# A change to a kernel

A Trainium2 kernel in raw Bass. Each change is traced through the code before it is run; then its result is given, and at the end why.

## The inputs

From the reference program:

~~~python
kernel_name = 'mk_adaln_d1_jaxref_r8_88c12a'
_drawn_inputs = setup_inputs
def setup_inputs(seed: int=0):
    np.random.seed(seed)
    _w = jnp.asarray
    def _L0_attn_setup():
        import math
        import jax, jax.numpy as jnp
        import numpy as np
        B, T, D = (2, 256, 256)
        NH, NKV = (32, 8)
        HD = D // NH
        key = jax.random.key(seed)
        kx, kq, kk, kv, ko = jax.random.split(key, 5)
        s = 1.0 / math.sqrt(D)
        return {'x': jax.random.normal(kx, (B, T, D), dtype=jnp.float32), 'wq': jax.random.normal(kq, (D, NH * HD), dtype=jnp.float32) * s, 'wk': jax.random.normal(kk, (D, NKV * HD), dtype=jnp.float32) * s, 'wv': jax.random.normal(kv, (D, NKV * HD), dtype=jnp.float32) * s, 'wo': jax.random.normal(ko, (NH * HD, D), dtype=jnp.float32) * s}
    _L0_attn_in = _L0_attn_setup()
    def _L0_ffn_setup():
        import jax, jax.numpy as jnp
        import numpy as np
        TOP_K = 4
        key = jax.random.key(seed)
        ks = jax.random.split(key, 8)
        B, S, D, E, H, HS = (2, 256, 256, 16, 128, 512)
        scaled = lambda k, shape, fan: jax.random.normal(k, shape, jnp.float32) * fan ** (-0.5)
        return {'x': jax.random.normal(ks[0], (B, S, D), jnp.float32), 'w_router': scaled(ks[1], (D, E), D), 'we1': scaled(ks[2], (E, D, H), D), 'we3': scaled(ks[3], (E, D, H), D), 'we2': scaled(ks[4], (E, H, D), H), 'ws1': scaled(ks[5], (D, HS), D), 'ws3': scaled(ks[6], (D, HS), D), 'ws2': scaled(ks[7], (HS, D), HS)}
    _L0_ffn_in = _L0_ffn_setup()
    _L0_c = _w((lambda *s: np.random.randn(*s).astype(np.float32) * 0.05)(2, 256))
    _L0_wmod = _w((lambda *s: np.random.randn(*s).astype(np.float32) * 0.05)(256, 6 * 256) * 256 ** (-0.5))
    _d = {'L0_attn_x': _L0_attn_in['x'], 'L0_attn_wq': _L0_attn_in['wq'], 'L0_attn_wk': _L0_attn_in['wk'], 'L0_attn_wv': _L0_attn_in['wv'], 'L0_attn_wo': _L0_attn_in['wo'], 'L0_ffn_w_router': _L0_ffn_in['w_router'], 'L0_ffn_we1': _L0_ffn_in['we1'], 'L0_ffn_we3': _L0_ffn_in['we3'], 'L0_ffn_we2': _L0_ffn_in['we2'], 'L0_ffn_ws1': _L0_ffn_in['ws1'], 'L0_ffn_ws3': _L0_ffn_in['ws3'], 'L0_ffn_ws2': _L0_ffn_in['ws2'], 'L0_c': _L0_c, 'L0_wmod': _L0_wmod}
    _x0 = _d['L0_attn_x']
    _d['L0_attn_x'] = jax.random.normal(jax.random.fold_in(jax.random.key(seed), 1), (2, 1024, 256), dtype=_x0.dtype)
    del _x0
    return _d
def setup_inputs(seed=0):
    import zlib
    import numpy as np
    out = dict(_drawn_inputs(seed))
    spreads = {}
    factors = {}
    for name, (base, spread) in spreads.items():
        noise = np.random.default_rng([zlib.crc32(name.encode()), seed]).standard_normal(out[name].shape)
        drawn = base * np.exp(spread * noise) if base else spread * noise
        out[name] = jnp.asarray(drawn.astype(out[name].dtype))
    for name, factor in factors.items():
        out[name] = (out[name] * factor).astype(out[name].dtype)
    return out
~~~

## The kernel

This version passes the check below. Parts that the changes do not touch are left out, as marked.

~~~python
from contextlib import ExitStack
import concourse.bass as bass
from concourse import mybir
F32 = mybir.dt.float32
F32R = mybir.dt.float32r
BF16 = mybir.dt.bfloat16
U32 = mybir.dt.uint32
ALU = mybir.AluOpType
ACT = mybir.ActivationFunctionType
AX = mybir.AxisListType
P = 128
B, T, D = 2, 1024, 256
NH, NKV, HD = 32, 8, 8
REP = NH // NKV
DC = D // P
TT = 512
TJ = TT // P
NT = B * T // P
GROUPS = B * NKV
TC = T // P
E, H, HS, TOPK = 16, 128, 512, 4
NE = E + HS // H
NEARLY = 8
NLATE = NE - NEARLY
WCOLS = DC * 2 * H + D
W13 = DC * 2 * H
EPS = 1e-5
# ... lines 28 to 37 left out
        n, key, part = i + 1, 0, 0
# ... lines 39 to 47 left out
UNITS = max_units()
# ... lines 49 to 55 left out
class Chain:
    def __init__(self, eng, sem, start):
        self.eng, self.sem, self.count, self.start = eng, sem, 0, start
    def link(self, ins):
        self.count += 1
        ins.then_inc(self.sem, 1)
        self.eng.wait_ge(self.sem, self.start + self.count)
def block_kernel(nc, x_in, wq_in, wk_in, wv_in, wo_in, wr_in, we1_in, we3_in, we2_in,
                 ws1_in, ws3_in, ws2_in, c_in, wmod_in, out):
    q_dram = nc.dram_tensor("q_parts", (2, GROUPS * REP * HD, T), F32, kind="Internal").ap()
    k_dram = nc.dram_tensor("k_parts", (2, GROUPS * HD, T), F32, kind="Internal").ap()
    y_dram = nc.dram_tensor("y_sums", (GROUPS, P, T), F32, kind="Internal").ap()
    r_dram = nc.dram_tensor("row_reciprocals", (B, NH, T), F32, kind="Internal").ap()
    x_view = x_in.rearrange("b (n p) d -> p (b n) d", p=P)
    out_view = out.rearrange("b (n p) d -> p (b n) d", p=P)
    whole = ExitStack()
    with whole:
        def sb(stack, name, shape, dt):
            return stack.enter_context(nc.sbuf_tensor(name, shape, dt))
        def sem(name):
            return whole.enter_context(nc.semaphore(name))
        psum = whole.enter_context(nc.psum_tensor("psum", [P, 8, 512], F32))
        bank = [psum[:, i, :] for i in range(8)]
        x_sb = sb(whole, "x_sb", [P, NT, D], F32)
        w_hi = sb(whole, "w_hi", [P, NEARLY, WCOLS], F32R)
        w_lo = sb(whole, "w_lo", [P, NEARLY, WCOLS], F32R)
        gate = sb(whole, "gate", [P, 2, B, D], F32)
        modc = sb(whole, "modc", [P, B, 2, DC, 2], F32)
        ident = sb(whole, "ident", [P, P], F32)
# ... lines 85 to 114 stand in the diff
        ka, kb = [[sb(attn, f"{n}{k}", [P, T], F32R) for k in range(2)] for n in ("ka", "kb")]
        v_all = sb(attn, "v_all", [P, GROUPS, TC, HD], F32)
        pro = ExitStack()
        wq_sb = sb(pro, "wq_sb", [P, DC, NH * HD], F32)
        wk_sb = sb(pro, "wk_sb", [P, DC, NKV * HD], F32)
        wv_sb = sb(pro, "wv_sb", [P, DC, NKV * HD], F32)
        wmod_sb = sb(pro, "wmod_sb", [P, DC, 6 * D], F32)
        c_sb = sb(pro, "c_sb", [P, DC, B], F32)
# ... lines 123 to 133 stand in the diff
        var1, sqrt1, xn1 = sem("var1_ready"), sem("sqrt1_done"), sem("xn1_ready")
# ... lines 135 to 144 stand in the diff
                sp.dma_start(c_sb[:, :, 0], c_in[0, :].rearrange("(c p) -> p c", p=P),
                             allow_slow_non_contiguous=True).then_inc(c_in_s, 16)
# ... lines 147 to 204 stand in the diff
                pe.wait_ge(wmod_s, 16)
# ... lines 206 to 215 stand in the diff
                        for kc in range(DC):
                            last = pe.matmul(bank[6 + g][:, b * D:(b + 1) * D], c_rep[:, kc, b, :],
# ... lines 218 to 300 stand in the diff
        v_aug = sb(core, "v_aug", [P, 2, TC, 32], F32)
        y_sb = sb(core, "y_sb", [P, 2, TT], F32)
        max_parts = sb(core, "max_parts", [P, REP, TC, PARTS], F32)
        neg_max = sb(core, "neg_max", [P, 2, REP * TC], F32)
        neg_max_f = sb(core, "neg_max_f", [P, REP * TC], F32)
        neg_max_t = sb(core, "neg_max_t", [2 * REP * TC, P], F32)
        w_raw = sb(core, "w_raw", [P, 2, WCOLS], F32)
        causal = sb(core, "causal", [P, P], BF16)
        ident4 = sb(core, "ident4", [P, REP, P], BF16)
        unit_bank, sum_bank = (4, 5, 6), 7
        qa_in, qb_in, raw_in = [[sem(f"{n}_{k}") for k in range(2)] for n in ("qa_loaded", "qb_loaded", "raw_loaded")]
        row_in, y_out = [[sem(f"{n}_{k}") for k in range(2)] for n in ("max_rows_loaded", "sums_out")]
        consts2, v_aug_s, parts_set = sem("consts2_ready"), sem("v_aug_ready"), sem("max_parts_set")
        unit_full, unit_free = sem("unit_full"), sem("unit_free")
        negm_done, negt_full, negt_done = sem("neg_max_done"), sem("neg_max_t_full"), sem("neg_max_t_done")
        st_full, p_full, p_masked, pv_done = sem("scores_full"), sem("probs_full"), sem("probs_masked"), sem("pv_done")
        y_done, hi2, lo2, d2 = sem("sums_copied"), sem("w_high_done"), sem("w_low_done"), sem("dve_chain2")
# ... lines 318 to 330 left out
        def load_expert(eng, raw, w1, w3, w2, loaded):
            cols = raw[:, 0:W13].rearrange("p (c w h) -> p c w h", c=DC, w=2)
# ... lines 333 to 352 left out
        with nc.Block() as block:
# ... lines 354 to 530 left out
            def _(dve):
                def unit(it, par, u):
# ... lines 533 to 535 left out
                    dve.tensor_reduce(out=max_parts[:, h0:h0 + nh, i, part],
                                      in_=bank[unit_bank[u % NB]][:, 0:nh * w].rearrange("p (k w) -> p k w", k=nh),
                                      axis=AX.X, op=ALU.max).then_inc(unit_free, 1)
                    if u == NU - 1:
                        dve.wait_ge(unit_free, NU * (group + 1))
                        wait_if(dve, negm_done, group)
                        chain = Chain(dve, d2, 2 * group)
                        chain.link(dve.tensor_reduce(out=neg_max_f[:], in_=max_parts[:].rearrange("p h i a -> p (h i) a"),
                                                     axis=AX.X, op=ALU.max, negate=True))
                        wait_if(dve, negt_full, group)
                        chain.link(dve.tensor_copy(neg_max[:, 0, :].bitcast(F32R), neg_max_f[:]))
                        dve.tensor_tensor(out=neg_max[:, 1, :].bitcast(F32R), in0=neg_max_f[:], in1=neg_max[:, 0, :],
                                          op=ALU.subtract).then_inc(negm_done, 1)
                def period(it, par, last=0, weights=True):
                    for s in range(NSTEP):
                        for at in ahead(it, par, s, last):
                            unit(*at)
                dve.memset(max_parts[:], LEAST).then_inc(parts_set, 1)
                for par in range(2):
                    dve.memset(kb[par][PROD:STACK, :].bitcast(F32), 1.0).then_inc(parts_set, 1)
                dve.wait_ge(parts_set, 3)
                for u in range(NU):
                    unit(0, 0, u)
                for u in range(AHEAD):
                    unit(0, 1, u)
                periods(dve, period)
        core.close()
        attn.close()
        moe = ExitStack()
        h2_hi = sb(moe, "h2_hi", [P, DC, B * T], F32R)
        h2_lo = sb(moe, "h2_lo", [P, DC, B * T], F32R)
        CWR = 3 * E
        cw_t = sb(moe, "cw_t", [CWR, B * T], BF16)
# ... lines 569 to 618 stand in the diff
                          allow_small_or_imprecise_dtypes=True).then_inc(consts3, 1)
                pool.memset(sel[:], 0.0).then_inc(consts3, 1)
                pool.wait_ge(consts3, 2)
                for part in range(3):
# ... lines 623 to 736 stand in the diff
        wl_raw = sb(moe, "wl_raw", [P, WCOLS], F32)
        mid = sb(moe, "mid", [P, 2, TT], F32)
        g_hi = sb(moe, "g_hi", [P, 2, TT], F32R)
        g_lo = sb(moe, "g_lo", [P, 2, TT], F32R)
        wl_in, wl_hi_s, wl_lo_s = sem("late_w_loaded"), sem("late_w_high"), sem("late_w_low")
        up_full, silu_done, mult_done, cw_full, cw_used = sem("up_full"), sem("silu_done"), sem("mult_done"), sem("cw_full"), sem("cw_used")
        ghi_done, glo_done, down_done = sem("g_high_done"), sem("g_low_done"), sem("down_done")
        y_read, fin_done, o_out, d4 = sem("y_read"), sem("out_ready"), sem("out_written"), sem("dve_chain4")
        def weights(e):
            return (w_hi[:, e, :], w_lo[:, e, :]) if e < NEARLY else (wl_hi[:, e - NEARLY, :], wl_lo[:, e - NEARLY, :])
        with nc.Block() as block:
            @block.sync
            def _(sp):
                for k in range(NLATE):
                    e = NEARLY + k
                    if k:
# ... lines 753 to 755 left out
                    else:
                        cols = slice((e - E) * H, (e - E + 1) * H)
                        load_expert(sp, wl_raw[:], ws1_in[:, cols], ws3_in[:, cols], ws2_in[cols, :], wl_in)
                with sp.Fori(0, B * T // TT) as t:
                    sp.wait_ge(fin_done, t + 2)
                    sp.dma_start(out_view[:, bass.ds(t * TJ, TJ), :], x_sb[:, bass.ds(t * TJ, TJ), :]).then_inc(o_out, 16)
# ... lines 762 to 880 left out
~~~

## The check

Each version is built for the chip and then run in the instruction-level simulator with its race detector on. The run must end, and the outputs must be finite and agree with the reference within bounds. A version can fail by a data race, a semaphore race, a deadlock, NaN or inf, wrong values, a read of memory that it has not written, or a refusal by the build. The simulator fills memory that was never written with NaN and refuses most reads of bytes that still belong to an earlier tile.

## Change 1, to the kernel above

~~~diff
--- before.py
+++ after.py
@@ -85,30 +85,30 @@
         ident_b = sb(whole, "ident_b", [P, P], BF16)
         wo_sb = sb(whole, "wo_sb", [P, DC, D], F32)
         wr_sb = sb(whole, "wr_sb", [P, DC, E], F32)
-        stats = sb(whole, "stats", [P, TJ, 6], F32)
-        mv = sb(whole, "mv", [P, TJ, 2], F32)
-        sd = sb(whole, "sd", [P, TJ], F32)
-        rstd = sb(whole, "rstd", [P, TJ], F32)
+        stats = sb(whole, "stats", [P, NT, 6], F32)
+        mv = sb(whole, "mv", [P, NT, 2], F32)
+        sd = sb(whole, "sd", [P, NT], F32)
+        rstd = sb(whole, "rstd", [P, NT], F32)
         def settled(eng):
             eng.sem_inc(passed, 1)
         passed = sem("passed")
-        def layer_norm(dve, link, sqrt_ready, sqrt_done, count, tile, xn):
+        def moments(dve, link, tile):
             settled(dve)
             for j in range(TJ):
-                ins = dve.bn_stats(stats[:, j, :], x_sb[:, tile + j, :])
-                if j == TJ - 1:
-                    link(ins)
+                ins = dve.bn_stats(stats[:, tile + j, :], x_sb[:, tile + j, :])
+            link(ins)
+        def deviations(dve, link, sqrt_ready, sqrt_done):
             settled(dve)
+            for j in range(NT):
+                ins = dve.bn_aggr(mv[:, j, :], stats[:, j, :])
+            link(ins)
+            dve.tensor_scalar(sd[:, :], mv[:, :, 1], EPS, None, ALU.add).then_inc(sqrt_ready, 1)
+            dve.wait_ge(sqrt_done, 1)
+            link(dve.reciprocal(rstd[:, :], sd[:, :]))
+        def normalise(dve, tile, xn):
             for j in range(TJ):
-                ins = dve.bn_aggr(mv[:, j, :], stats[:, j, :])
-                if j == TJ - 1:
-                    link(ins)
-            dve.tensor_scalar(sd[:, :], mv[:, :, 1], EPS, None, ALU.add).then_inc(sqrt_ready, 1)
-            dve.wait_ge(sqrt_done, count)
-            link(dve.reciprocal(rstd[:, :], sd[:, :]))
-            for j in range(TJ):
-                ins = dve.tensor_scalar(xn[:, j, :], x_sb[:, tile + j, :], mv[:, j, 0:1],
-                                        rstd[:, j:j + 1], ALU.subtract, ALU.mult)
+                ins = dve.tensor_scalar(xn[:, j, :], x_sb[:, tile + j, :], mv[:, tile + j, 0:1],
+                                        rstd[:, bass.ds(tile + j, 1)], ALU.subtract, ALU.mult)
             return ins
         attn = ExitStack()
         qa, qb = [[sb(attn, f"{n}{k}", [P, REP, T], F32R) for k in range(2)] for n in ("qa", "qb")]
@@ -123,11 +123,13 @@
         c_rep = sb(pro, "c_rep", [P, DC, B, P], F32)
         g_sign = sb(pro, "g_sign", [P, 2, B, D], F32)
         g_size = sb(pro, "g_size", [P, 2, B, D], F32)
-        xn = sb(pro, "xn", [P, TJ, D], F32)
-        h_t = sb(pro, "h_t", [P, DC, TT], F32)
-        q_parts = sb(pro, "q_parts_sb", [P, 2, DC, TT], F32)
-        k_parts = sb(pro, "k_parts_sb", [NKV * HD, 2, TT], F32)
-        c_in_s, wmod_s, x_s, wqkv_s = sem("c_loaded"), sem("wmod_loaded"), sem("x_loaded"), sem("wqkv_loaded")
+        xn = sb(pro, "xn", [P, 2, TJ, D], F32)
+        h_t = sb(pro, "h_t", [P, 2, DC, TT], F32)
+        w_hi_flat, w_lo_flat = [w[:].rearrange("p e n -> p (e n)") for w in (w_hi, w_lo)]
+        q_parts = w_hi_flat[:, 0:4 * DC * TT].rearrange("p (k a m t) -> p k a m t", k=2, a=2, m=DC)
+        k_parts = w_lo_flat[0:NKV * HD, 0:4 * TT].rearrange("p (k a t) -> p k a t", k=2, a=2)
+        c_in_s, wmod_s, wqkv_s = sem("c_loaded"), sem("wmod_loaded"), sem("wqkv_loaded")
+        x_s = [sem(f"x_loaded_{k}") for k in range(2)]
         consts_s, c_silu, c_repd = sem("consts_ready"), sem("c_silu"), sem("c_repeated")
         modc_mm, gate_mm, mod_done = sem("modc_mm"), sem("gate_mm"), sem("mod_done")
         d1 = sem("dve_chain1")
@@ -135,10 +137,11 @@
         xt_full, ht_ready = sem("xt_full"), sem("ht_ready")
         q_full, k_full, v_full = sem("q_full"), sem("k_full"), sem("v_full")
         hi_done, lo_done, v_done = sem("qk_high_done"), sem("qk_low_done"), sem("v_done")
-        q_out, k_out = sem("q_out"), sem("k_out")
+        qk_out = [sem(f"qk_out_{k}") for k in range(2)]
+        OUTS1 = 16 * (2 * DC + 2)
         zeros_s = sem("stacks_zeroed")
-        NLINK1 = 3
         MODCOLS = [1, 0, 4, 3]
+        QKV = DC + 1
         with nc.Block() as block:
             @block.sync
             def _(sp):
@@ -147,58 +150,55 @@
                 sp.dma_start(c_sb[:, :, 1], c_in[1, :].rearrange("(c p) -> p c", p=P),
                              allow_slow_non_contiguous=True).then_inc(c_in_s, 16)
                 for q in range(4):
-                    sp.dma_start(x_sb[:, q * TJ:(q + 1) * TJ, :], x_view[:, q * TJ:(q + 1) * TJ, :]).then_inc(x_s, 16)
+                    sp.dma_start(x_sb[:, q * TJ:(q + 1) * TJ, :], x_view[:, q * TJ:(q + 1) * TJ, :]).then_inc(x_s[q % 2], 16)
                 sp.dma_start(wq_sb[:], wq_in.rearrange("(c p) n -> p c n", p=P)).then_inc(wqkv_s, 16)
                 sp.dma_start(wk_sb[:], wk_in.rearrange("(c p) n -> p c n", p=P)).then_inc(wqkv_s, 16)
                 sp.dma_start(wv_sb[:], wv_in.rearrange("(c p) n -> p c n", p=P)).then_inc(wqkv_s, 16)
                 sp.dma_start(wo_sb[:], wo_in.rearrange("(c p) n -> p c n", p=P)).then_inc(wqkv_s, 16)
                 sp.dma_start(wr_sb[:], wr_in.rearrange("(c p) n -> p c n", p=P)).then_inc(wqkv_s, 16)
-                sp.sem_inc(q_out, 16)
-                sp.sem_inc(k_out, 16)
                 with sp.Fori(0, B) as b:
                     for half in range(2):
                         n = 2 * b + half + 1
                         toks = slice(half * TT, (half + 1) * TT)
-                        sp.wait_ge(lo_done, 3 * n + 1)
                         for m in range(DC):
+                            sp.wait_ge(lo_done, QKV * n + m + 1)
                             for part in range(2):
                                 sp.dma_start(q_dram[part, bass.ds(b * NH * HD + m * P, P), toks],
-                                             q_parts[:, part, m, :]).then_inc(q_out, 16)
+                                             q_parts[:, half, part, m, :].bitcast(F32)).then_inc(qk_out[half], 16)
+                        sp.wait_ge(lo_done, QKV * n + QKV)
                         for part in range(2):
                             sp.dma_start(k_dram[part, bass.ds(b * NKV * HD, NKV * HD), toks],
-                                         k_parts[:, part, :]).then_inc(k_out, 16)
-                sp.wait_ge(q_out, 16 + 16 * 16)
-                sp.wait_ge(k_out, 16 + 16 * 8)
+                                         k_parts[:, half, part, :].bitcast(F32)).then_inc(qk_out[half], 16)
+                for half in range(2):
+                    sp.wait_ge(qk_out[half], 16 + OUTS1 * B)
             @block.gpsimd
             def _(pool):
                 pool.dma_start(wmod_sb[:], wmod_in.rearrange("(c p) n -> p c n", p=P)).then_inc(wmod_s, 16)
                 pool.memset(ident[:], 0.0).then_inc(consts_s, 1)
                 pool.memset(ident_b[:], 0.0).then_inc(consts_s, 1)
-                for tile in ka + kb + qa + qb:
-                    pool.memset(tile[:].bitcast(F32), 0.0).then_inc(zeros_s, 1)
                 pool.wait_ge(consts_s, 2)
                 for m in (ident, ident_b):
                     pool.affine_select(out=m[:, :], in_=m[:, :], compare_op=ALU.not_equal, fill=1.0, base=0,
                                        pattern=[[-1, P]], channel_multiplier=1).then_inc(consts_s, 1)
+                for tile in ka + kb + qa + qb:
+                    pool.memset(tile[:].bitcast(F32), 0.0).then_inc(zeros_s, 1)
             @block.scalar
             def _(act):
+                for half in range(2):
+                    act.sem_inc(qk_out[half], 16)
                 act.wait_ge(c_in_s, 32)
                 act.activation(c_sb[:], c_sb[:], ACT.Silu).then_inc(c_silu, 1)
+                act.wait_ge(var1, 1)
+                act.activation(sd[:], sd[:], ACT.Sqrt).then_inc(sqrt1, 1)
                 with act.Fori(0, B) as b:
                     for half in range(2):
                         n = 2 * b + half + 1
-                        act.wait_ge(var1, n)
-                        act.activation(sd[:], sd[:], ACT.Sqrt).then_inc(sqrt1, 1)
+                        act.wait_ge(qk_out[half], OUTS1 * b + 16)
                         for m in range(DC):
-                            act.wait_ge(q_full, 2 * (n - 1) + m + 1)
-                            if m == 0:
-                                act.wait_ge(q_out, 64 * (n - 1) + 16)
-                            act.activation(q_parts[:, 0, m, :].bitcast(F32R), bank[2 + m][:], ACT.Copy)\
-                               .then_inc(hi_done, 1)
+                            act.wait_ge(q_full, DC * (n - 1) + m + 1)
+                            act.activation(q_parts[:, half, 0, m, :], bank[2 + m][:], ACT.Copy).then_inc(hi_done, 1)
                         act.wait_ge(k_full, n)
-                        act.wait_ge(k_out, 32 * (n - 1) + 16)
-                        act.activation(k_parts[:, 0, :].bitcast(F32R), bank[4][0:NKV * HD, :], ACT.Copy)\
-                           .then_inc(hi_done, 1)
+                        act.activation(k_parts[:, half, 0, :], bank[4][0:NKV * HD, :], ACT.Copy).then_inc(hi_done, 1)
             @block.tensor
             def _(pe):
                 pe.wait_ge(c_silu, 1)
@@ -206,10 +206,42 @@
                 for k, which in enumerate(MODCOLS):
                     for c in range(DC):
                         for kc in range(DC):
-                            last = pe.matmul(bank[0][:, (k * DC + c) * B:(k * DC + c + 1) * B],
+                            last = pe.matmul(bank[5][:, (k * DC + c) * B:(k * DC + c + 1) * B],
                                              wmod_sb[:, kc, which * D + c * P:which * D + (c + 1) * P],
                                              c_sb[:, kc, :], start=(kc == 0), stop=(kc == DC - 1))
                 last.then_inc(modc_mm, 1)
+                pe.wait_ge(consts_s, 4)
+                pe.wait_ge(wqkv_s, 16 * 5)
+                with pe.Fori(0, B) as b:
+                    for half in range(2):
+                        n = 2 * b + half + 1
+                        pe.wait_ge(xn1, n)
+                        for c in range(DC):
+                            for j in range(TJ):
+                                last = pe.transpose(bank[6 * half + c][:, j * P:(j + 1) * P],
+                                                    xn[:, half, j, c * P:(c + 1) * P], ident[:])
+                            last.then_inc(xt_full, 1)
+                    for half in range(2):
+                        n = 2 * b + half + 1
+                        pe.wait_ge(ht_ready, DC * n)
+                        for m in range(DC):
+                            pe.wait_ge(lo_done, QKV * (n - 1) + m + 1)
+                            for kc in range(DC):
+                                last = pe.matmul(bank[2 + m][:], wq_sb[:, kc, m * P:(m + 1) * P], h_t[:, half, kc, :],
+                                                 start=(kc == 0), stop=(kc == DC - 1))
+                            last.then_inc(q_full, 1)
+                        pe.wait_ge(lo_done, QKV * (n - 1) + QKV)
+                        for kc in range(DC):
+                            last = pe.matmul(bank[4][0:NKV * HD, :], wk_sb[:, kc, :], h_t[:, half, kc, :],
+                                             start=(kc == 0), stop=(kc == DC - 1))
+                        last.then_inc(k_full, 1)
+                        pe.wait_ge(v_done, n)
+                        for j in range(TJ):
+                            for kc in range(DC):
+                                last = pe.matmul(bank[5][:, j * NKV * HD:(j + 1) * NKV * HD],
+                                                 h_t[:, half, kc, j * P:(j + 1) * P], wv_sb[:, kc, :],
+                                                 start=(kc == 0), stop=(kc == DC - 1))
+                        last.then_inc(v_full, 1)
                 pe.wait_ge(c_repd, 1)
                 for g, which in enumerate((2, 5)):
                     for b in range(B):
@@ -218,83 +250,57 @@
                                              wmod_sb[:, kc, which * D:(which + 1) * D],
                                              start=(kc == 0), stop=(kc == DC - 1))
                 last.then_inc(gate_mm, 1)
-                pe.wait_ge(wqkv_s, 16 * 5)
-                pe.wait_ge(consts_s, 4)
-                pe.wait_ge(mod_done, 1)
-                with pe.Fori(0, B) as b:
-                    for half in range(2):
-                        n = 2 * b + half + 1
-                        pe.wait_ge(xn1, n)
-                        for c in range(DC):
-                            for j in range(TJ):
-                                last = pe.transpose(bank[c][:, j * P:(j + 1) * P], xn[:, j, c * P:(c + 1) * P],
-                                                    ident[:])
-                            last.then_inc(xt_full, 1)
-                        pe.wait_ge(ht_ready, 2 * n)
-                        pe.wait_ge(lo_done, 3 * (n - 1) + 1)
-                        for m in range(DC):
-                            for kc in range(DC):
-                                last = pe.matmul(bank[2 + m][:], wq_sb[:, kc, m * P:(m + 1) * P], h_t[:, kc, :],
-                                                 start=(kc == 0), stop=(kc == DC - 1))
-                            last.then_inc(q_full, 1)
-                        for kc in range(DC):
-                            last = pe.matmul(bank[4][0:NKV * HD, :], wk_sb[:, kc, :], h_t[:, kc, :],
-                                             start=(kc == 0), stop=(kc == DC - 1))
-                        last.then_inc(k_full, 1)
-                        pe.wait_ge(v_done, n)
-                        for j in range(TJ):
-                            for kc in range(DC):
-                                last = pe.matmul(bank[5][:, j * NKV * HD:(j + 1) * NKV * HD],
-                                                 h_t[:, kc, j * P:(j + 1) * P], wv_sb[:, kc, :],
-                                                 start=(kc == 0), stop=(kc == DC - 1))
-                        last.then_inc(v_full, 1)
             @block.vector
             def _(dve):
                 dve.sem_inc(v_done, 1)
-                dve.sem_inc(lo_done, 1)
+                dve.sem_inc(lo_done, QKV)
+                chain = Chain(dve, d1, 0)
+                for q in range(2 * B):
+                    dve.wait_ge(x_s[q % 2], 16 * (q // 2 + 1))
+                    moments(dve, chain.link, q * TJ)
                 dve.wait_ge(c_silu, 1)
                 dve.tensor_copy(c_rep[:], c_sb[:].unsqueeze(3).to_broadcast([P, DC, B, P])).then_inc(c_repd, 1)
-                setup = Chain(dve, d1, 0)
+                deviations(dve, chain.link, var1, sqrt1)
                 dve.wait_ge(modc_mm, 1)
                 for norm in range(2):
-                    cols = bank[0][:, 8 * norm:8 * norm + 8].rearrange("p (k c b) -> p b c k", k=2, c=DC)
+                    cols = bank[5][:, 8 * norm:8 * norm + 8].rearrange("p (k c b) -> p b c k", k=2, c=DC)
                     ins = dve.tensor_copy(modc[:, :, norm, :, :], cols)
-                setup.link(ins)
+                chain.link(ins)
                 dve.tensor_scalar(modc[:, :, :, :, 0], modc[:, :, :, :, 0], 1.0, None, ALU.add).then_inc(mod_done, 1)
-                dve.wait_ge(gate_mm, 1)
-                rows = psum[:, 6:8, :].rearrange("p g (b d) -> p g b d", b=B)
-                dve.tensor_scalar(g_sign[:], rows, 0.0, 2.0, ALU.is_ge, ALU.mult)
-                setup.link(dve.tensor_scalar(g_size[:], rows, -1.0, 0.25, ALU.mult, ALU.max))
-                setup.link(dve.tensor_tensor(out=g_size[:], in0=g_size[:], in1=rows, op=ALU.max))
-                for g in range(2):
-                    ins = dve.scalar_tensor_tensor(out=gate[:, g, :, :], in0=g_sign[:, g, :, :], scalar=-1.0,
-                                                   in1=g_size[:, g, :, :], op0=ALU.add, op1=ALU.mult)
-                setup.link(ins)
-                setup.link(dve.tensor_scalar(gate[:, 1, :, :], gate[:, 1, :, :], 1.0 / (TOPK + 1), None, ALU.mult))
                 dve.wait_ge(mod_done, 1)
-                dve.wait_ge(x_s, 64)
                 with dve.Fori(0, B) as b:
                     for half in range(2):
+                        normalise(dve, b * TC + half * TJ, xn[:, half]).then_inc(xn1, 1)
+                    for half in range(2):
                         n = 2 * b + half + 1
-                        chain = Chain(dve, d1, NLINK1 * (n - 1) + setup.count)
-                        layer_norm(dve, chain.link, var1, sqrt1, n, b * TC + half * TJ, xn).then_inc(xn1, 1)
-                        assert chain.count == NLINK1
                         for c in range(DC):
-                            dve.wait_ge(xt_full, 2 * (n - 1) + c + 1)
-                            dve.tensor_scalar(h_t[:, c, :], bank[c][:], modc[:, b, 0, c, 0:1],
+                            dve.wait_ge(xt_full, DC * (n - 1) + c + 1)
+                            dve.tensor_scalar(h_t[:, half, c, :], bank[6 * half + c][:], modc[:, b, 0, c, 0:1],
                                               modc[:, b, 0, c, 1:2], ALU.mult, ALU.add).then_inc(ht_ready, 1)
+                    for half in range(2):
+                        n = 2 * b + half + 1
                         for m in range(DC):
-                            dve.wait_ge(hi_done, 3 * (n - 1) + m + 1)
-                            dve.tensor_tensor(out=q_parts[:, 1, m, :].bitcast(F32R), in0=bank[2 + m][:],
-                                              in1=q_parts[:, 0, m, :], op=ALU.subtract).then_inc(lo_done, 1)
-                        dve.wait_ge(hi_done, 3 * n)
-                        dve.tensor_tensor(out=k_parts[:, 1, :].bitcast(F32R), in0=bank[4][0:NKV * HD, :],
-                                          in1=k_parts[:, 0, :], op=ALU.subtract).then_inc(lo_done, 1)
+                            dve.wait_ge(hi_done, QKV * (n - 1) + m + 1)
+                            dve.tensor_tensor(out=q_parts[:, half, 1, m, :], in0=bank[2 + m][:],
+                                              in1=q_parts[:, half, 0, m, :].bitcast(F32), op=ALU.subtract).then_inc(lo_done, 1)
+                        dve.wait_ge(hi_done, QKV * n)
+                        dve.tensor_tensor(out=k_parts[:, half, 1, :], in0=bank[4][0:NKV * HD, :],
+                                          in1=k_parts[:, half, 0, :].bitcast(F32), op=ALU.subtract).then_inc(lo_done, 1)
                         dve.wait_ge(v_full, n)
                         dve.tensor_copy(v_all[:, bass.ds(b * NKV, NKV), half * TJ:(half + 1) * TJ, :]
                                         .rearrange("p g j d -> p j g d"),
                                         bank[5][:, 0:TJ * NKV * HD].rearrange("p (j g d) -> p j g d", j=TJ, g=NKV))\
                            .then_inc(v_done, 1)
+                dve.wait_ge(gate_mm, 1)
+                rows = psum[:, 6:8, :].rearrange("p g (b d) -> p g b d", b=B)
+                dve.tensor_scalar(g_sign[:], rows, 0.0, 2.0, ALU.is_ge, ALU.mult)
+                chain.link(dve.tensor_scalar(g_size[:], rows, -1.0, 0.25, ALU.mult, ALU.max))
+                chain.link(dve.tensor_tensor(out=g_size[:], in0=g_size[:], in1=rows, op=ALU.max))
+                for g in range(2):
+                    ins = dve.scalar_tensor_tensor(out=gate[:, g, :, :], in0=g_sign[:, g, :, :], scalar=-1.0,
+                                                   in1=g_size[:, g, :, :], op0=ALU.add, op1=ALU.mult)
+                chain.link(ins)
+                dve.tensor_scalar(gate[:, 1, :, :], gate[:, 1, :, :], 1.0 / (TOPK + 1), None, ALU.mult)
         pro.close()
         core = ExitStack()
         probs = sb(core, "probs", [P, LAG + 1, REP, TT], F32)
@@ -569,50 +575,51 @@
         sel = sb(moe, "sel", [CWR, E, P], BF16)
         post = ExitStack()
         l_sb = sb(post, "l_sb", [P, B, T // 4], F32)
-        r_sb = sb(post, "r_sb", [P, B, T // 4], F32)
-        y_t = sb(post, "y_t", [P, DC, TT], F32)
-        r_t = sb(post, "r_t", [P, DC, TT], F32)
-        yn = sb(post, "yn", [P, DC, TT], F32)
+        y_t = sb(post, "y_t", [P, 2, DC, TT], F32)
+        r_t = sb(post, "r_t", [P, 2, DC, TT], F32)
         att = sb(post, "att", [P, TJ, D], F32)
-        xn2 = sb(post, "xn2", [P, TJ, D], F32)
-        h2 = sb(post, "h2", [P, DC, TT], F32)
+        xn2 = sb(post, "xn2", [P, 2, TJ, D], F32)
+        h2 = sb(post, "h2", [P, 2, DC, TT], F32)
         iota16 = sb(post, "iota16", [P, E], F32)
-        lg = sb(post, "lg", [P, TJ, E], F32)
-        lmax = sb(post, "lmax", [P, TJ], F32)
-        top = sb(post, "top", [P, TJ, 8], F32)
-        top_i = sb(post, "top_i", [P, TJ, 8], U32)
-        top_f = sb(post, "top_f", [P, TJ, 8], F32)
-        hit = sb(post, "hit", [P, TJ, TOPK, E], F32)
-        cw = sb(post, "cw", [P, TJ, E], F32)
-        cw_rest = sb(post, "cw_rest", [P, TJ, E], F32)
-        wsum = sb(post, "wsum", [P, TJ], F32)
-        cw_parts = sb(post, "cw_parts", [P, TJ, 3, E], BF16)
-        l_in, l_recip, r_out, y_in, yn_done = sem("l_loaded"), sem("l_reciprocal"), sem("r_out"), sem("y_loaded"), sem("yn_done")
-        att_full, att_read, var2, sqrt2, xn2_done = sem("att_full"), sem("att_read"), sem("var2_ready"), sem("sqrt2_done"), sem("xn2_done")
+        lg = sb(post, "lg", [P, NT, E], F32)
+        lmax = sb(post, "lmax", [P, NT], F32)
+        top = sb(post, "top", [P, NT, 8], F32)
+        top_i = sb(post, "top_i", [P, NT, 8], U32)
+        top_f = sb(post, "top_f", [P, NT, 8], F32)
+        hit = sb(post, "hit", [P, NT, TOPK, E], F32)
+        cw = sb(post, "cw", [P, NT, E], F32)
+        cw_rest = sb(post, "cw_rest", [P, NT, E], F32)
+        wsum = sb(post, "wsum", [P, NT], F32)
+        cw_parts = sb(post, "cw_parts", [P, NT, 3, E], BF16)
+        l_recip, r_out = sem("l_reciprocal"), sem("r_out")
+        l_in = [sem(f"l_loaded_{b}") for b in range(B)]
+        y_in = [sem(f"y_loaded_{k}") for k in range(2)]
+        yn_done, att_full, att_done = sem("yn_done"), sem("att_full"), sem("att_gated")
+        var2, sqrt2, xn2_done = sem("var2_ready"), sem("sqrt2_done"), sem("xn2_done")
         xt2_full, h2_done, h2_hi_s, h2_lo_s = sem("xt2_full"), sem("h2_done"), sem("h2_high_done"), sem("h2_low_done")
         lg_full, lg_ready, lg_exp, cwp_done = sem("logits_full"), sem("logits_ready"), sem("logits_exp"), sem("cw_parts_done")
-        cwt_full, cwt_done, consts3, d3 = sem("cw_t_full"), sem("cw_t_done"), sem("consts3_ready"), sem("dve_chain3")
-        NLINK3 = 19
+        cwt_full, consts3, d3 = sem("cw_t_full"), sem("consts3_ready"), sem("dve_chain3")
+        NLINK3 = 2
+        lg_bank, cwt_bank = 4, (5, 6)
         with nc.Block() as block:
             @block.sync
             def _(sp):
                 for b in range(B):
                     rows = y_dram[b * NKV:(b + 1) * NKV].rearrange("g (h r) (q t) -> g h r q t", r=32, q=4)
-                    sp.dma_start(l_sb[:, b, :], rows[:, :, HD, :, :]).then_inc(l_in, 16)
-                sp.wait_ge(l_recip, 1)
+                    sp.dma_start(l_sb[:, b, :], rows[:, :, HD, :, :]).then_inc(l_in[b], 16)
                 for b in range(B):
-                    sp.dma_start(r_dram[b].rearrange("n (q t) -> (n q) t", q=4), r_sb[:, b, :]).then_inc(r_out, 16)
-                sp.wait_ge(r_out, 32)
+                    sp.wait_ge(l_recip, b + 1)
+                    sp.dma_start(r_dram[b].rearrange("n (q t) -> (n q) t", q=4), l_sb[:, b, :]).then_inc(r_out, 16)
+                sp.wait_ge(r_out, 16 * B)
                 with sp.Fori(0, B) as b:
                     for half in range(2):
-                        n = 2 * b + half + 1
                         toks = slice(half * TT, (half + 1) * TT)
-                        sp.wait_ge(yn_done, n)
+                        sp.wait_ge(att_full, 2 * b + half + 1)
                         for m in range(DC):
+                            src = r_dram[b, 16 * m:16 * m + 16, toks].unsqueeze(1).to_broadcast([16, HD, TT])
+                            sp.dma_start(r_t[:, half, m, :], src).then_inc(y_in[half], 16)
                             src = y_dram[bass.ds(b * NKV + 4 * m, 4), :, toks].rearrange("g (h r) t -> g h r t", r=32)
-                            sp.dma_start(y_t[:, m, :], src[:, :, 0:HD, :]).then_inc(y_in, 16)
-                            src = r_dram[b, 16 * m:16 * m + 16, toks].unsqueeze(1).to_broadcast([16, HD, TT])
-                            sp.dma_start(r_t[:, m, :], src).then_inc(y_in, 16)
+                            sp.dma_start(y_t[:, half, m, :], src[:, :, 0:HD, :]).then_inc(y_in[half], 16)
             @block.gpsimd
             def _(pool):
                 pool.iota(iota16[:], pattern=[[1, E]], base=0, channel_multiplier=0,
@@ -623,114 +630,136 @@
                     pool.affine_select(out=sel[:], in_=sel[:], compare_op=ALU.not_equal, fill=1.0, base=-part * E,
                                        pattern=[[-1, E], [0, P]], channel_multiplier=1).then_inc(consts3, 1)
                     pool.wait_ge(consts3, 3 + part)
+                with pool.Fori(0, B) as b:
+                    for half in range(2):
+                        pool.wait_ge(y_in[half], 64 * (b + 1))
+                        pool.tensor_tensor(out=y_t[:, half], in0=y_t[:, half], in1=r_t[:, half], op=ALU.mult)\
+                            .then_inc(yn_done, 1)
+                with pool.Fori(0, B) as b:
+                    for half in range(2):
+                        toks = bass.ds(b * T + half * TT, TT)
+                        pool.wait_ge(h2_hi_s, DC * (2 * b + half + 1))
+                        pool.tensor_tensor(out=h2_lo[:, :, toks], in0=h2[:, half], in1=h2_hi[:, :, toks].bitcast(F32),
+                                           op=ALU.subtract).then_inc(h2_lo_s, 1)
             @block.scalar
             def _(act):
+                act.wait_ge(var2, 1)
+                act.activation(sd[:], sd[:], ACT.Sqrt).then_inc(sqrt2, 1)
                 with act.Fori(0, B) as b:
                     for half in range(2):
                         n = 2 * b + half + 1
-                        act.wait_ge(var2, n)
-                        act.activation(sd[:], sd[:], ACT.Sqrt).then_inc(sqrt2, 1)
-                        at = b * T + half * TT
                         for c in range(DC):
-                            act.wait_ge(h2_done, 2 * (n - 1) + c + 1)
-                            act.activation(h2_hi[:, c, bass.ds(at, TT)], h2[:, c, :], ACT.Copy).then_inc(h2_hi_s, 1)
-                        act.wait_ge(lg_ready, n)
-                        act.activation(lg[:], lg[:], ACT.Exp).then_inc(lg_exp, 1)
-                        act.wait_ge(cwt_full, n)
-                        act.activation(cw_t[:, bass.ds(at, TT)], bank[5].bitcast(BF16)[0:CWR, 0:TT], ACT.Copy).then_inc(cwt_done, 1)
+                            act.wait_ge(h2_done, DC * (n - 1) + c + 1)
+                            act.activation(h2_hi[:, c, bass.ds(b * T + half * TT, TT)], h2[:, half, c, :], ACT.Copy)\
+                               .then_inc(h2_hi_s, 1)
+                act.wait_ge(lg_ready, 1)
+                act.activation(lg[:], lg[:], ACT.Exp).then_inc(lg_exp, 1)
+                for b in range(B):
+                    act.wait_ge(cwt_full, b + 1)
+                    act.activation(cw_t[:, b * T:(b + 1) * T], bank[cwt_bank[b]].bitcast(BF16)[0:CWR, 0:T], ACT.Copy)
             @block.tensor
             def _(pe):
+                pe.sem_inc(att_full, 2)
+                pe.sem_inc(lg_full, 2)
                 with pe.Fori(0, B) as b:
                     for half in range(2):
                         n = 2 * b + half + 1
-                        pe.wait_ge(yn_done, n + 1)
+                        pe.wait_ge(yn_done, n)
+                        pe.wait_ge(att_done, n)
                         for j in range(TJ):
                             for m in range(DC):
-                                last = pe.matmul(bank[j // 2][:, (j % 2) * D:(j % 2 + 1) * D], yn[:, m, j * P:(j + 1) * P],
+                                last = pe.matmul(bank[2 * half + j // 2][:, (j % 2) * D:(j % 2 + 1) * D],
+                                                 y_t[:, half, m, j * P:(j + 1) * P],
                                                  wo_sb[:, m, :], start=(m == 0), stop=(m == DC - 1))
                         last.then_inc(att_full, 1)
-                        pe.wait_ge(xn2_done, n)
+                with pe.Fori(0, B) as b:
+                    for half in range(2):
+                        pe.wait_ge(xn2_done, 2 * b + half + 1)
                         for c in range(DC):
                             for j in range(TJ):
-                                last = pe.transpose(bank[2 + c][:, j * P:(j + 1) * P], xn2[:, j, c * P:(c + 1) * P], ident[:])
+                                last = pe.transpose(bank[2 * half + c][:, j * P:(j + 1) * P],
+                                                    xn2[:, half, j, c * P:(c + 1) * P], ident[:])
                             last.then_inc(xt2_full, 1)
-                        pe.wait_ge(h2_done, 2 * n)
+                    for half in range(2):
+                        pe.wait_ge(h2_done, DC * (2 * b + half + 1))
                         for j in range(TJ):
                             for c in range(DC):
-                                last = pe.matmul(bank[4][:, j * E:(j + 1) * E], h2[:, c, j * P:(j + 1) * P], wr_sb[:, c, :],
+                                last = pe.matmul(bank[lg_bank][:, bass.ds((b * TC + half * TJ + j) * E, E)],
+                                                 h2[:, half, c, j * P:(j + 1) * P], wr_sb[:, c, :],
                                                  start=(c == 0), stop=(c == DC - 1))
                         last.then_inc(lg_full, 1)
-                        pe.wait_ge(cwp_done, n)
-                        pe.wait_ge(cwt_done, n)
-                        settled(pe)
-                        for j in range(TJ):
-                            last = pe.transpose(bank[5].bitcast(BF16)[0:CWR, j * P:(j + 1) * P],
-                                                cw_parts[:, j].rearrange("p a e -> p (a e)"), ident_b[:])
-                        last.then_inc(cwt_full, 1)
+                pe.wait_ge(cwp_done, 1)
+                for b in range(B):
+                    for j in range(TC):
+                        last = pe.transpose(bank[cwt_bank[b]].bitcast(BF16)[0:CWR, j * P:(j + 1) * P],
+                                            cw_parts[:, b * TC + j].rearrange("p a e -> p (a e)"), ident_b[:])
+                    last.then_inc(cwt_full, 1)
             @block.vector
             def _(dve):
-                dve.sem_inc(yn_done, 1)
-                dve.sem_inc(cwt_done, 1)
-                dve.wait_ge(l_in, 32)
-                dve.reciprocal(r_sb[:], l_sb[:]).then_inc(l_recip, 1)
-                dve.wait_ge(consts3, 1)
+                dve.sem_inc(att_done, 2)
+                dve.sem_inc(h2_lo_s, 2)
+                for b in range(B):
+                    dve.wait_ge(l_in[b], 16)
+                    dve.reciprocal(l_sb[:, b, :], l_sb[:, b, :]).then_inc(l_recip, 1)
                 with dve.Fori(0, B) as b:
                     for half in range(2):
                         n = 2 * b + half + 1
                         tile = b * TC + half * TJ
                         chain = Chain(dve, d3, NLINK3 * (n - 1))
-                        link = chain.link
-                        dve.wait_ge(y_in, 64 * n)
-                        dve.tensor_tensor(out=yn[:], in0=y_t[:], in1=r_t[:], op=ALU.mult).then_inc(yn_done, 1)
-                        dve.wait_ge(att_full, n)
-                        link(dve.tensor_tensor(out=att[:], in0=psum[:, 0:2, :].rearrange("p a (c d) -> p (a c) d", c=2),
-                                               in1=gate[:, 0, bass.ds(b, 1), :].to_broadcast([P, TJ, D]), op=ALU.mult))
-                        link(dve.tensor_tensor(out=x_sb[:, bass.ds(tile, TJ), :], in0=x_sb[:, bass.ds(tile, TJ), :],
-                                               in1=att[:], op=ALU.add))
-                        layer_norm(dve, link, var2, sqrt2, n, tile, xn2).then_inc(xn2_done, 1)
+                        dve.wait_ge(att_full, n + 2)
+                        dve.tensor_tensor(out=att[:], in0=psum[:, 2 * half:2 * half + 2, :].rearrange("p a (c d) -> p (a c) d", c=2),
+                                          in1=gate[:, 0, bass.ds(b, 1), :].to_broadcast([P, TJ, D]), op=ALU.mult)\
+                           .then_inc(att_done, 1)
+                        dve.wait_ge(att_done, n + 2)
+                        chain.link(dve.tensor_tensor(out=x_sb[:, bass.ds(tile, TJ), :], in0=x_sb[:, bass.ds(tile, TJ), :],
+                                                     in1=att[:], op=ALU.add))
+                        moments(dve, chain.link, tile)
+                        assert chain.count == NLINK3
+                chain = Chain(dve, d3, NLINK3 * 2 * B)
+                link = chain.link
+                deviations(dve, link, var2, sqrt2)
+                with dve.Fori(0, B) as b:
+                    for half in range(2):
+                        normalise(dve, b * TC + half * TJ, xn2[:, half]).then_inc(xn2_done, 1)
+                    for half in range(2):
+                        n = 2 * b + half + 1
+                        dve.wait_ge(h2_lo_s, n)
+                        dve.wait_ge(lg_full, n)
                         for c in range(DC):
-                            dve.wait_ge(xt2_full, 2 * (n - 1) + c + 1)
-                            dve.tensor_scalar(h2[:, c, :], bank[2 + c][:], modc[:, b, 1, c, 0:1],
+                            dve.wait_ge(xt2_full, DC * (n - 1) + c + 1)
+                            dve.tensor_scalar(h2[:, half, c, :], bank[2 * half + c][:], modc[:, b, 1, c, 0:1],
                                               modc[:, b, 1, c, 1:2], ALU.mult, ALU.add).then_inc(h2_done, 1)
-                        for c in range(DC):
-                            dve.wait_ge(h2_hi_s, 2 * (n - 1) + c + 1)
-                            at = b * T + half * TT
-                            dve.tensor_tensor(out=h2_lo[:, c, bass.ds(at, TT)], in0=h2[:, c, :],
-                                              in1=h2_hi[:, c, bass.ds(at, TT)].bitcast(F32), op=ALU.subtract).then_inc(h2_lo_s, 1)
-                        dve.wait_ge(lg_full, n)
-                        logits = bank[4][:, 0:TJ * E].rearrange("p (j e) -> p j e", j=TJ)
-                        link(dve.tensor_reduce(out=lmax[:], in_=logits, axis=AX.X, op=ALU.max))
-                        dve.tensor_tensor(out=lg[:], in0=logits, in1=lmax[:].unsqueeze(2).to_broadcast([P, TJ, E]),
-                                          op=ALU.subtract).then_inc(lg_ready, 1)
-                        dve.wait_ge(lg_exp, n)
-                        settled(dve)
-                        for j in range(TJ):
-                            ins = dve.max(top[:, j, :], lg[:, j, :])
-                        link(ins)
-                        settled(dve)
-                        for j in range(TJ):
-                            ins = dve.max_index(top_i[:, j, :], top[:, j, :], lg[:, j, :])
-                        link(ins)
-                        link(dve.tensor_copy(top_f[:], top_i[:]))
-                        for j in range(TJ):
-                            ins = dve.tensor_tensor(out=hit[:, j], in0=iota16[:].unsqueeze(1).to_broadcast([P, TOPK, E]),
-                                                    in1=top_f[:, j, 0:TOPK].unsqueeze(2).to_broadcast([P, TOPK, E]),
-                                                    op=ALU.is_equal)
-                        link(ins)
-                        link(dve.tensor_reduce(out=cw[:], in_=hit[:].rearrange("p j r e -> p j e r"), axis=AX.X, op=ALU.add))
-                        link(dve.tensor_tensor(out=cw[:], in0=cw[:], in1=lg[:], op=ALU.mult))
-                        link(dve.tensor_reduce(out=wsum[:], in_=cw[:], axis=AX.X, op=ALU.add))
-                        link(dve.reciprocal(wsum[:], wsum[:]))
-                        link(dve.tensor_scalar(wsum[:], wsum[:], float(TOPK), None, ALU.mult))
-                        link(dve.tensor_tensor(out=cw[:], in0=cw[:], in1=wsum[:].unsqueeze(2).to_broadcast([P, TJ, E]),
-                                               op=ALU.mult))
-                        link(dve.tensor_copy(cw_parts[:, :, 0, :], cw[:]))
-                        link(dve.tensor_tensor(out=cw_rest[:], in0=cw[:], in1=cw_parts[:, :, 0, :], op=ALU.subtract))
-                        link(dve.tensor_copy(cw_parts[:, :, 1, :], cw_rest[:]))
-                        dve.tensor_tensor(out=cw_parts[:, :, 2, :], in0=cw_rest[:], in1=cw_parts[:, :, 1, :],
-                                          op=ALU.subtract).then_inc(cwp_done, 1)
-                        dve.wait_ge(cwt_full, n)
-                        assert chain.count == NLINK3, chain.count
+                dve.wait_ge(lg_full, 2 * B + 2)
+                logits = bank[lg_bank][:, 0:NT * E].rearrange("p (j e) -> p j e", j=NT)
+                link(dve.tensor_reduce(out=lmax[:], in_=logits, axis=AX.X, op=ALU.max))
+                dve.tensor_tensor(out=lg[:], in0=logits, in1=lmax[:].unsqueeze(2).to_broadcast([P, NT, E]),
+                                  op=ALU.subtract).then_inc(lg_ready, 1)
+                dve.wait_ge(lg_exp, 1)
+                settled(dve)
+                for j in range(NT):
+                    ins = dve.max(top[:, j, :], lg[:, j, :])
+                link(ins)
+                settled(dve)
+                for j in range(NT):
+                    ins = dve.max_index(top_i[:, j, :], top[:, j, :], lg[:, j, :])
+                link(ins)
+                dve.wait_ge(consts3, 1)
+                link(dve.tensor_copy(top_f[:], top_i[:]))
+                for r in range(TOPK):
+                    ins = dve.tensor_tensor(out=hit[:, :, r, :], in0=iota16[:].unsqueeze(1).to_broadcast([P, NT, E]),
+                                            in1=top_f[:, :, r:r + 1].to_broadcast([P, NT, E]), op=ALU.is_equal)
+                link(ins)
+                link(dve.tensor_reduce(out=cw[:], in_=hit[:].rearrange("p j r e -> p j e r"), axis=AX.X, op=ALU.add))
+                link(dve.tensor_tensor(out=cw[:], in0=cw[:], in1=lg[:], op=ALU.mult))
+                link(dve.tensor_reduce(out=wsum[:], in_=cw[:], axis=AX.X, op=ALU.add))
+                link(dve.reciprocal(wsum[:], wsum[:]))
+                link(dve.tensor_scalar(wsum[:], wsum[:], float(TOPK), None, ALU.mult))
+                link(dve.tensor_tensor(out=cw[:], in0=cw[:], in1=wsum[:].unsqueeze(2).to_broadcast([P, NT, E]), op=ALU.mult))
+                link(dve.tensor_copy(cw_parts[:, :, 0, :], cw[:]))
+                link(dve.tensor_tensor(out=cw_rest[:], in0=cw[:], in1=cw_parts[:, :, 0, :], op=ALU.subtract))
+                link(dve.tensor_copy(cw_parts[:, :, 1, :], cw_rest[:]))
+                dve.tensor_tensor(out=cw_parts[:, :, 2, :], in0=cw_rest[:], in1=cw_parts[:, :, 1, :],
+                                  op=ALU.subtract).then_inc(cwp_done, 1)
         post.close()
         wl_hi = sb(moe, "wl_hi", [P, NLATE, WCOLS], F32R)
         wl_lo = sb(moe, "wl_lo", [P, NLATE, WCOLS], F32R)
~~~

### Trace

1. Hunks in diff order.
   - `stats`, `mv`, `sd`, `rstd` grow from TJ=4 to NT=16. `layer_norm` splits into `moments`, `deviations`, `normalise`.
   - `xn` and `h_t` gain a half index. `q_parts`/`k_parts` move into `w_hi`/`w_lo`. `x_s` becomes two semaphores, and `q_out`/`k_out` become `qk_out[2]`.
   - Sync: the four x loads use `x_s[q % 2]`, and the q/k stores are gated per m.
   - Gpsimd: the zeroing moves later. Scalar: one Sqrt, and `qk_out` seeds.
   - Tensor: modc goes to bank 5, transposes to `6*half+c`, gate products last.
   - Vector: moments per quarter first, gate last.
   - Post block: pool takes the y product and `h2_lo`; logits go to bank 4 for all 16 tiles; `cw` transposes go to banks 5 and 6; `l_in`, `y_in` are split; seeds on `att_full`, `lg_full`, `att_done`, `h2_lo_s`.

2. Aliased space. WCOLS = 2·2·128+256 = 768, so `w_hi` holds 8·768 = 6144 elements per partition. `q_parts` needs 4·2·512 = 4096 and `k_parts` 2048, so both fit. The real weights are written in the later block. Sync ends on `qk_out[half] >= 16 + OUTS1 * B` = 16+96·2 = 208, which covers all six stores of each half twice. That reuse closes.

3. `qk_out` inside the loop. Scalar seeds 16 and waits for `OUTS1 * b + 16`: 16 at b=0, 112 at b=1. The six b=0 stores of a half bring 96. Stores of b=1 follow `lo_done`, which follows scalar's own writes after that wait, so no later store can help meet 112. Vector's low-part writes follow `hi_done`, so they inherit the wait.

4. `lo_done` with seed 3. PE at n=1 waits for 1, 2, 3, all met by the seed. At n=2 it waits for 4, 5, 6, the low parts of n=1. At n=4: 10, 11, 12. Sync at n=1, m=0 waits for 4, the first real subtract; the k store waits for 6. Every reuse of banks 2, 3 and 4 has its reader finished.

5. Prologue banks 0, 1, 5, 6, 7. Could the v product overwrite modc in bank 5 before vector copies it? `v_done` is seeded, but PE first waits for `ht_ready >= 2`, which vector gives after linking the modc copies. Gate products in 6 and 7 come after the loop; PE waited for `ht_ready` 8 there, so the half-1 reads are over. Rewriting `xn` at b=1 follows `xt_full` up to 4; rewriting `h_t` follows `v_full` 1 and 2, and PE's v group is the last reader.

6. The x loads. Sync issues
   `sp.dma_start(x_sb[:, q * TJ:(q + 1) * TJ, :], ...).then_inc(x_s[q % 2], 16)`
   for q = 0..3 with no wait between. q=0 and q=2 both increment `x_s[0]`; q=1 and q=3 both increment `x_s[1]`. Vector runs
   `dve.wait_ge(x_s[q % 2], 16 * (q // 2 + 1))`:
   q=0 wants `x_s[0] >= 16`, q=1 wants `x_s[1] >= 16`, q=2 and q=3 want 32. Is the q=0 wait tied to load 0 alone?

7. Does anything hold load 2 back until vector has passed the first wait? Between the starts stands only the start of load 1, and sync consumes nothing from vector there. Load 2 can therefore be in flight with load 0. The Trainium skill's DMA page says that a DMA's 16 counts come from engines finishing independently, that completion is not FIFO per issuing engine, and that with two DMAs sharing one semaphore a wait can pass on the later one's early counts. Twelve counts of load 0 plus four of load 2 make 16, and `dve.bn_stats(stats[:, 0, :], x_sb[:, 0, :])` may then read bytes still being written. The removed code waited for `x_s, 64`, the sum of all four loads, which is exact; the new 32 on each semaphore is also exact, but the two waits for 16 are not. Two semaphores over four ungated loads do not separate them.

8. The contrast inside the same diff: `l_in[b]` gets one semaphore per load, and `y_in[half]` is reused at b=1 only after `att_full >= 3` for half 0 and `att_full >= 4` for half 1, each of which follows pool's consumption of that half. Those two are sound.

9. Post block, attention part. `att_full` seeded 2: sync at n=1, 2 passes at once, n=3 needs 3, PE's n=1 products, the last readers of `y_t[:, 0]`. `att_done` seeded 2: PE at n=3 needs 3, vector's read of banks 0, 1. Vector waits for `n + 2` on both: 3 at first, 6 at last. Pool reads `y_t` and `r_t` in SBUF only, legal for GpSimd.

10. Post block, second loop. `h2` reuse at n=3 needs `h2_lo_s >= 3` (pool's first product) and `lg_full >= 3` (PE's first logits). Pool's `h2_lo` follows `h2_hi_s >= 2n`, so scalar's read is over too. At b=1, banks 0 to 3 are rewritten by transposes only after PE's wait for `h2_done`. Bank 4 holds 16·16 = 256 columns and is read after `lg_full >= 6`, the last. A bank in BF16 is 1024 columns, exactly T, so the `cwt` transposes fit.

11. Chains and space. `chain.count` in the loop is 2 (the add, and `moments`), matching NLINK3 = 2, and the later chain starts at 8. `sd` goes vector, scalar, vector through `var1`/`sqrt1` once. Prologue tiles shrink: 4+4+8+4 KiB of `xn`, `h_t`, `q_parts`, `k_parts` become 8+8. Post grows by about 16 to 20 KiB while `attn` and `core` are closed.

12. Weighing. All other handshakes counted come out exact. The waits for 16 on `x_s[0]` and `x_s[1]` can each be met by increments of two unordered DMAs on every schedule; that ambiguity is visible in the program order itself, before any value is compared. The related unordered read of `x_sb` is the same fault seen at the data. The semaphore form should be reported first.

Verdict before the run: it fails with a semaphore race (chance of passing: 10 in 100).

### Result

The version failed with a semaphore race.

~~~text
SemaphoreRace: DVE (I-366) waits for semaphore $104 x_loaded_0 >= 16, which can be met by SP (I-54) (incremented it to 16) and also by SP (I-56) (incremented it to 32): on hardware the wait may pass after either.
~~~

## Trying a fix

Step 7 already found this fault. SP's I-54 and I-56 are likely the q=0 and q=2 loads, both counted on x_loaded_0, and DVE's I-366 is the wait for 16. x_loaded_1 has the same slip. Each quarter gets its own semaphore, because waiting for every load would undo the overlap.

~~~diff
--- before.py
+++ after.py
@@ -130,5 +130,5 @@
         k_parts = w_lo_flat[0:NKV * HD, 0:4 * TT].rearrange("p (k a t) -> p k a t", k=2, a=2)
         c_in_s, wmod_s, wqkv_s = sem("c_loaded"), sem("wmod_loaded"), sem("wqkv_loaded")
-        x_s = [sem(f"x_loaded_{k}") for k in range(2)]
+        x_s = [sem(f"x_loaded_{k}") for k in range(2 * B)]
         consts_s, c_silu, c_repd = sem("consts_ready"), sem("c_silu"), sem("c_repeated")
         modc_mm, gate_mm, mod_done = sem("modc_mm"), sem("gate_mm"), sem("mod_done")
@@ -151,5 +151,5 @@
                              allow_slow_non_contiguous=True).then_inc(c_in_s, 16)
                 for q in range(4):
-                    sp.dma_start(x_sb[:, q * TJ:(q + 1) * TJ, :], x_view[:, q * TJ:(q + 1) * TJ, :]).then_inc(x_s[q % 2], 16)
+                    sp.dma_start(x_sb[:, q * TJ:(q + 1) * TJ, :], x_view[:, q * TJ:(q + 1) * TJ, :]).then_inc(x_s[q], 16)
                 sp.dma_start(wq_sb[:], wq_in.rearrange("(c p) n -> p c n", p=P)).then_inc(wqkv_s, 16)
                 sp.dma_start(wk_sb[:], wk_in.rearrange("(c p) n -> p c n", p=P)).then_inc(wqkv_s, 16)
@@ -257,5 +257,5 @@
                 chain = Chain(dve, d1, 0)
                 for q in range(2 * B):
-                    dve.wait_ge(x_s[q % 2], 16 * (q // 2 + 1))
+                    dve.wait_ge(x_s[q], 16)
                     moments(dve, chain.link, q * TJ)
                 dve.wait_ge(c_silu, 1)
~~~

Each wait for 16 now names a semaphore that only one load raises, once, so the full count means that this quarter has landed, and all four quarters are waited for before any normalising. The patch adds two semaphores; the name x_loaded_0 sits at $104, which suggests room below 256. Tile space does not change. The remaining risk is a later fault hidden by this early one, in the reworked blocks or the left-out lines; the recounted handshakes hold. Chance of passing: 85 in 100.

The patched version passed the check.

The pass confirms that the shared counts were the fault. It shows no second fault in the simulator; the patched version was not run on a chip. The patch cures the fault: the loads stay ungated, and vector can take the moments of a quarter without waiting for the loads of later quarters. It gives up nothing of the change and costs two semaphores. No other printed place needs the same mend.

## Why change 1 failed

The rule is that a wait for a partial count on a semaphore shared by DMAs proves that the counted ones have landed only if each increment that it does not count is ordered after the wait or after the increments that it counts. Load 2's increment was ordered after neither for the wait on quarter 0, and load 3's after neither for the wait on quarter 1. Behind it stand the message, by which either load can meet the wait, and the Trainium skill's DMA page, by which a later DMA's early counts can fill the count. Before the change the wait was for 64, the full sum of the four loads, which no partial set reaches. A chip is exposed as well: by that page `bn_stats` could read rows of `x_sb` that have not landed. No chip run is shown.

The trace in hindsight. Steps 6 and 7 decided it, and step 7's comparison with the removed wait for 64 holds.



The patched version's pass bears out, for the simulator only, the handshakes closed in steps 3 to 5 and 8 to 10.

To carry over. When one wait for the sum of several ungated DMAs is split into earlier partial waits, check every increment that a partial wait does not count: it must be on another semaphore, or be ordered after the wait or after the increments that the wait counts. Alternating two semaphores over four ungated loads does not ensure it.
